# A change to a kernel

A Trainium2 kernel in Tile for eight cores. Each change is traced through the code before it is run; then its result is given, and at the end why.

## The inputs

From the reference program:

~~~python
kernel_name = 'mk_flamingo_gated_d1_seqx_r4_ec1fc5'
~~~

The reference program's inputs, by name, type and shape, before any split over the cores:

~~~text
x: bfloat16 [32, 256, 256]
ctx_1024: bfloat16 [32, 77, 256]
g_xattn: bfloat16 [1]
g_ffn: bfloat16 [1]
L0_xattn_ln_g: bfloat16 [256]
L0_xattn_ln_b: bfloat16 [256]
L0_xattn_w_in: bfloat16 [1024, 256]
L0_xattn_wp_w1: bfloat16 [128, 256]
L0_xattn_wp_b1: bfloat16 [128]
L0_xattn_wp_ln_g: bfloat16 [128]
L0_xattn_wp_ln_b: bfloat16 [128]
L0_xattn_wp_w2: bfloat16 [3, 128]
L0_xattn_wp_b2: bfloat16 [3]
L0_xattn_w_out: bfloat16 [256, 1024]
L0_xattn_b_out: bfloat16 [256]
L0_ffn_Wq: bfloat16 [256, 256]
L0_ffn_Wk: bfloat16 [256, 256]
L0_ffn_Wv: bfloat16 [256, 256]
L0_ffn_Wo: bfloat16 [256, 256]
L0_ffn_Wff: bfloat16 [256, 256]
~~~

## The kernel

This version passes the check below.

~~~python
import contextlib
import numpy as np
import concourse.bass as bass
from concourse import mybir
from concourse.libnrt import (
    PhysicalAddress,
    get_dma_mask_from_physical,
    logical_to_physical_core_id,
)
BF = mybir.dt.bfloat16
F32 = mybir.dt.float32
I32 = mybir.dt.int32
ALU = mybir.AluOpType
ACT = mybir.ActivationFunctionType
AX = mybir.AxisListType
NB = 4
M = 77
H = 8
NTOK = 8192.0
NCTX = 32.0 * 77.0
CH = ("core_a", "core_b", "hbm")
def input_shard_spec():
    return {
        "x": (CH, None, None),
        "ctx_1024": (CH, None, None),
    }
def _const_table():
    t = np.zeros((128, 400), np.float32)
    eye = np.eye(128, dtype=np.float32)
    t[:, 0:128] = eye
    t[:, 128:256] = eye - 1.0 / 128.0
    t[:, 256:384] = 1.0 - eye
    p = np.arange(128)
    odd = (p // 16) % 2
    t[:, 388] = 1.0
    t[:, 390] = (1 - odd) / 16.0
    t[:, 391] = odd / 16.0
    t[:, 392] = p % 32 == 16
    t[:, 393] = p % 32 == 0
    t[:, 394] = 1 - odd
    t[:, 395] = odd
    t[77, 387] = 1.0
    t[:, 388] = 1.0
    return t
def _send_to_rank0(tc, cc, dst_of_rank, src, sem, acquire):
    for arm in tc.SwitchCoreId([mybir.EngineType.Pool], n=256):
        rank = arm.logical % 8
        if rank == 0:
            cc.wait_inc(sem, acquire[1], acquire=[acquire[0]])
            continue
        root = logical_to_physical_core_id(
            arm.logical - rank, arm.node_id_4 & 1, trn_type="TRN2"
        )
        pa = PhysicalAddress.from_phys(root, node_id=arm.node_id_4)
        mask = get_dma_mask_from_physical(arm.pa.phys, root)
        engines = [e for e in range(16) if mask >> e & 1][:8]
        cc.remote_dma(
            dst_of_rank(rank),
            src,
            remote_sem=sem,
            pid=pa.pnc,
            routing_id=arm.pa.rid,
            dma_engine_mask=sum(1 << e for e in engines),
        )
def kernel(tc, ins, outs):
    nc = tc.nc
    V, S, G, T = nc.vector, nc.scalar, nc.gpsimd, nc.tensor
    out = outs[0]
    x, ctx = ins["x"], ins["ctx_1024"]
    table = nc.inline_tensor(_const_table(), name="ctab")
    with contextlib.ExitStack() as es:
        cp = es.enter_context(tc.sbuf_pool(name="const", bufs=1))
        wk = es.enter_context(tc.sbuf_pool(name="work", bufs=2))
        psA = es.enter_context(tc.psum_pool(name="psA", bufs=2))
        psB = es.enter_context(tc.psum_pool(name="psB", bufs=4))
        dr = es.enter_context(tc.tile_pool(name="dr", bufs=1, space=bass.MemoryType.DRAM))
        def big():
            return psA.tile([128, 1024], F32, name="big")
        def mm():
            return psB.tile([128, 512], F32, name="mm")
        def st():
            return mm()
        def q4(name, shape, dt=BF):
            return wk.tile(shape, dt, name=name, tag="q4", bufs=14)
        gat = cp.tile([128, NB, 8, 512], BF, name="gat")
        g8 = cp.tile([128, 8, 2, 260], BF, name="g8")
        cc = es.enter_context(
            tc.collective(
                replica_groups=[list(range(8))],
                shared_outs=[gat[:], g8[:]],
                sems=1 + NB,
            )
        )
        pid = nc.sync.partition_id()
        xs = cp.tile([128, NB, 2, 256], BF, name="xs")
        ctab = cp.tile([128, 400], F32, name="ctabs")
        gb = cp.tile([128, 2, 256], BF, name="gb")
        cx = cp.tile([M, NB, 256], BF, name="cx")
        nc.sync.dma_start(out=xs[:, 0:2], in_=x[0:2].rearrange("b (p j) d -> p b j d", j=2))
        nc.scalar.dma_start(out=xs[:, 2:4], in_=x[2:4].rearrange("b (p j) d -> p b j d", j=2))
        nc.sync.dma_start(out=cx[:], in_=ctx.rearrange("b m d -> m b d"))
        nc.scalar.dma_start(out=gb[:, 0, :], in_=ins["L0_xattn_ln_g"][:].partition_broadcast(128))
        nc.scalar.dma_start(out=gb[:, 1, :], in_=ins["L0_xattn_ln_b"][:].partition_broadcast(128))
        nc.sync.dma_start(out=ctab[:], in_=table[:, :])
        win = q4("win", [128, H, 256])
        nc.sync.dma_start(out=win[:], in_=ins["L0_xattn_w_in"].rearrange("(h d) k -> d h k", h=H))
        wout = q4("wout", [128, 2, 1024])
        nc.sync.dma_start(out=wout[:], in_=ins["L0_xattn_w_out"].rearrange("(o p) k -> p o k", o=2))
        gg = cp.tile([128, 2], BF, name="gg")
        G.dma_start(out=gg[:, 0:1], in_=ins["g_xattn"][:].partition_broadcast(128))
        G.dma_start(out=gg[:, 1:2], in_=ins["g_ffn"][:].partition_broadcast(128))
        w1 = cp.tile([128, 256], BF, name="w1")
        nc.sync.dma_start(out=w1[:], in_=ins["L0_xattn_wp_w1"][:, :])
        wqkv = cp.tile([128, 3, 2, 256], BF, name="wqkv")
        for i, n in enumerate(("Wq", "Wk", "Wv")):
            nc.sync.dma_start(out=wqkv[:, i], in_=ins["L0_ffn_" + n].rearrange("(k p) c -> p k c", k=2))
        wof = cp.tile([128, 2, 512], BF, name="wof")
        nc.sync.dma_start(out=wof[:, :, 0:256], in_=ins["L0_ffn_Wo"].rearrange("(k p) c -> p k c", k=2))
        wff = cp.tile([128, 2, 256], BF, name="wff")
        nc.sync.dma_start(out=wff[:], in_=ins["L0_ffn_Wff"].rearrange("(k p) c -> p k c", k=2))
        wpr = cp.tile([8, 3, 128], BF, name="wpr")
        for i, n in enumerate(("wp_b1", "wp_ln_g", "wp_ln_b")):
            nc.sync.dma_start(out=wpr[:, i], in_=ins["L0_xattn_" + n][:].partition_broadcast(8))
        w2 = cp.tile([8, 3, 128], BF, name="w2")
        nc.sync.dma_start(out=w2[:], in_=ins["L0_xattn_wp_w2"][:, :].partition_broadcast(8))
        b2 = cp.tile([8, 3], BF, name="b2")
        nc.sync.dma_start(out=b2[:], in_=ins["L0_xattn_wp_b2"][:].partition_broadcast(8))
        bo = cp.tile([128, 256], BF, name="bo")
        nc.sync.dma_start(out=bo[:], in_=ins["L0_xattn_b_out"][:].partition_broadcast(128))
        cpow = cp.tile([128, 2, 32], F32, name="cpow")
        V.memset(cpow[:, 0], -0.5)
        V.memset(cpow[:, 1], 0.5)
        ones_b = cp.tile([128, 1], BF, name="ones_b")
        V.memset(ones_b[:], 1.0)
        mean_b = cp.tile([128, 1], BF, name="mean_b")
        V.memset(mean_b[:], 1.0 / 128.0)
        ones8 = cp.tile([8, 128], F32, name="ones8")
        V.memset(ones8[:], 1.0)
        y = cp.tile([128, NB * 2, 258], BF, name="y")
        G.memset(y[:, :, 256:258], 1.0)
        pay = cp.tile([128, 2, 260], BF, name="pay")
        G.memset(pay[:], 0.0)
        tg = cp.tile([128, 2], F32, name="tg")
        def rsqrt(o, i, col=0):
            p, n = o.shape[0], o.shape[1]
            G.tensor_tensor(o, i, cpow[0:p, col, 0:n], op=ALU.pow)
        def ln_stats(xin, ntile, rows, double, tagn):
            mv = wk.tile([128, 4, 2], F32, name="mv", tag=tagn + "mv")
            bs = wk.tile([128, 4, 6], F32, name="bs", tag=tagn + "bs")
            for t in range(ntile):
                V.bn_stats(bs[0:rows, t], xin[:, t, :])
            for t in range(ntile):
                V.bn_aggr(mv[0:rows, t], bs[0:rows, t])
            rs = wk.tile([128, 4], F32, name="rs", tag=tagn + "rs")
            vv = wk.tile([128, 4], F32, name="vv", tag=tagn + "vv")
            if double:
                V.tensor_scalar(vv[0:rows, 0:ntile], mv[0:rows, 0:ntile, 1], 1.0 + 1e-5, 1e-10, op0=ALU.mult, op1=ALU.add)
            else:
                V.tensor_scalar(vv[0:rows, 0:ntile], mv[0:rows, 0:ntile, 1], 1e-5, None, op0=ALU.add)
            rsqrt(rs[0:rows, 0:ntile], vv[0:rows, 0:ntile])
            return mv, rs
        def ln_apply(o, xin, ntile, rows, mv, rs):
            for t in range(ntile):
                V.tensor_scalar(o[:, t, :], xin[:, t, :], mv[0:rows, t, 0:1], rs[0:rows, t : t + 1], op0=ALU.subtract, op1=ALU.mult)
        def ln_apply_act(o, xin, ntile, rows, mv, rs, tagn):
            nb = wk.tile([128, 4], F32, name="nb", tag=tagn + "nb")
            V.scalar_tensor_tensor(nb[0:rows, 0:ntile], mv[0:rows, 0:ntile, 0], -1.0, rs[0:rows, 0:ntile], op0=ALU.mult, op1=ALU.mult)
            for t in range(ntile):
                S.activation(o[:, t, :], xin[:, t, :], ACT.Identity, scale=rs[0:rows, t : t + 1], bias=nb[0:rows, t : t + 1])
        fill = cp.tile([128, 512], BF, name="fill")
        V.memset(fill[:], 0.0)
        def warm(p, n):
            for _ in range(n):
                T.matmul(p[:, 0:512], fill[:, 0:128], fill[:], start=True, stop=True)
        def keep(n, pool=mm):
            warm(pool(), n)
        cb = cp.tile([128, 384], BF, name="cb")
        G.tensor_copy(cb[:], ctab[:, 0:384])
        ident = cb[:, 0:128]
        tmat = cb[:, 0:256]
        offd = cb[:, 256:384]
        e77, ones_f = (ctab[:, c : c + 1] for c in (387, 388))
        qmask, qone, kmask = ([ctab[:, c + e : c + e + 1] for e in range(2)] for c in (390, 392, 394))
        S.activation(tg[:], gg[:], ACT.Tanh)
        xst = []
        for g in range(2):
            xg = xs[:, 2 * g : 2 * g + 2].rearrange("p b j d -> p (b j) d")
            xst.append((xg, ln_stats(xg, 4, 128, True, "l1")))
        wT = cp.tile([128, 2, H, 128], BF, name="wT")
        wcT = cp.tile([128, 2, H, 128], BF, name="wcT")
        wbar = cp.tile([128, 2, H], BF, name="wbar")
        def w_in_part(k, q):
            for c in range(2):
                h0 = 4 * q + 2 * c
                p = mm()
                for i in range(2):
                    T.matmul(p[:, i * 256 : i * 256 + 256], win[:, h0 + i, k * 128 : k * 128 + 128], tmat, start=True, stop=True)
                pv = p[:].rearrange("p (i c) -> p i c", i=2)
                S.copy(wT[:, k, h0 : h0 + 2], pv[:, :, 0:128])
                S.copy(wcT[:, k, h0 : h0 + 2], pv[:, :, 128:256])
        yh = [q4("yh", [128, 4, 256]) for g in range(2)]
        yc = cp.tile([M, NB, 256], BF, name="yc")
        ych = q4("ych", [M, NB, 256])
        cps = big()
        warm(cps, 16)
        def y_scale(g):
            yb = y[:, 4 * g : 4 * g + 4, 0:256]
            V.tensor_tensor(yh[g][:], yh[g][:], gb[:, 0:1, :].to_broadcast([128, 4, 256]), op=ALU.mult)
            V.tensor_tensor(yb, yh[g][:], gb[:, 1:2, :].to_broadcast([128, 4, 256]), op=ALU.add)
        def cov(g):
            for t in range(4 * g, 4 * g + 4):
                for mh in range(2):
                    T.matmul(cps[:, mh * 512 : mh * 512 + 257], y[:, t, mh * 128 : mh * 128 + 128], y[:, t, 0:257], start=(t == 0), stop=(t == 7))
        with tc.high_priority():
            ln_apply(yh[0], xst[0][0], 4, 128, *xst[0][1])
            ln_apply_act(yh[1], xst[1][0], 4, 128, *xst[1][1], "l1")
            y_scale(0)
            cov(0)
            y_scale(1)
            cov(1)
            cst = ln_stats(cx, NB, M, False, "lc")
            ln_apply_act(ych, cx, NB, M, *cst, "lc")
            V.tensor_tensor(ych[:], ych[:], gb[0:M, 0:1, :].to_broadcast([M, NB, 256]), op=ALU.mult)
            V.tensor_tensor(yc[:], ych[:], gb[0:M, 1:2, :].to_broadcast([M, NB, 256]), op=ALU.add)
            ps = st()
            for k in range(2):
                for b in range(NB):
                    T.matmul(ps[:, k : k + 1], yc[:, b, k * 128 : k * 128 + 128], ones_b[0:M], start=(b == 0), stop=(b == NB - 1))
            S.copy(pay[:, :, 0:257], cps[:].rearrange("p (a b) -> p a b", a=2)[:, :, 0:257])
            S.copy(pay[:, :, 257], ps[:, 0:2])
            inc = cc.remote_dma_broadcast_einops(
                g8[:].rearrange("p r a b -> p r (a b)"), pay[:].rearrange("p a b -> p (a b)"), remote_sem=cc.sems[0], repeat="R p f -> S p R f"
            )
            cc.wait_inc(cc.sems[0], inc, acquire=[g8[:]])
        w_in_part(0, 0)
        w_in_part(0, 1)
        w_in_part(1, 0)
        w_in_part(1, 1)
        ps = st()
        for k in range(2):
            for h in range(H):
                T.matmul(ps[:, k * 8 + h : k * 8 + h + 1], win[:, h, k * 128 : k * 128 + 128], mean_b[:], start=True, stop=True)
        S.copy(wbar[:].rearrange("p k h -> p (k h)"), ps[:, 0:16])
        def y_transposed(b):
            yT = wk.tile([128, 2, 256], BF, name="yT", bufs=4)
            p = psB.tile([128, 2, 256], BF, name="trp2", tag="mm")
            for k in range(2):
                for j in range(2):
                    T.transpose(p[:, k, j * 128 : j * 128 + 128], y[:, 2 * b + j, k * 128 : k * 128 + 128], ident)
            V.tensor_copy(yT[:], p[:])
            return yT
        yTs = [y_transposed(0), y_transposed(1)]
        ycT = cp.tile([128, 2, NB, M], BF, name="ycT")
        ycp = psB.tile([128, 2, NB, 128], BF, name="ycp", tag="mm")
        for b in range(NB):
            for k in range(2):
                T.transpose(ycp[:, k, b, 0:M], yc[:, b, k * 128 : k * 128 + 128], ident[0:M, 0:M])
        V.tensor_copy(ycT[:], ycp[:, :, :, 0:M])
        def stats_in(ps, rows, n, tagn):
            sq = wk.tile([128, 2, 32], F32, name="hsq", tag=tagn + "a")
            V.tensor_copy(sq[0:rows, :, 0:n], ps[0:rows, 0 : 2 * n].rearrange("p (a n) -> p a n", a=2))
            return sq
        def head_stats(sq, rows, n, rinv, ratio, tagn):
            nt = wk.tile([128, 3, 32], F32, name="nwt", tag=tagn + "c")
            y0, a, c = (nt[0:rows, k, 0:n] for k in range(3))
            i = sq[0:rows, 0, 0:n]
            t = wk.tile([128, 2, 32], F32, name="hst", tag=tagn + "b")
            t0, t1 = t[0:rows, 0, 0:n], t[0:rows, 1, 0:n]
            V.tensor_scalar(a.bitcast(I32), i.bitcast(I32), 1, None, op0=ALU.logical_shift_right)
            V.tensor_tensor(t0, sq[0:rows, 1, 0:n], sq[0:rows, 1, 0:n], op=ALU.mult)
            V.tensor_scalar(y0.bitcast(I32), a.bitcast(I32), -1, 0x5F3759DF, op0=ALU.mult, op1=ALU.add)
            V.scalar_tensor_tensor(t0, t0, -128.0, i, op0=ALU.mult, op1=ALU.add)
            V.scalar_tensor_tensor(a, y0, -0.5, y0, op0=ALU.mult, op1=ALU.mult)
            V.tensor_scalar(t0, t0, 1.0 / 127.0, 0.0, op0=ALU.mult, op1=ALU.max)
            V.tensor_tensor(c, a, i, op=ALU.mult)
            V.tensor_scalar(t1, t0, 1.0, None, op0=ALU.add)
            V.scalar_tensor_tensor(y0, c, 1.5, y0, op0=ALU.add, op1=ALU.mult)
            V.reciprocal(t1, t1)
            V.scalar_tensor_tensor(a, y0, -0.5, y0, op0=ALU.mult, op1=ALU.mult)
            V.tensor_scalar(t0, t0, 1.0, 2.0, op0=ALU.min, op1=ALU.mult)
            V.tensor_tensor(c, a, i, op=ALU.mult)
            V.tensor_tensor(ratio, t0, t1, op=ALU.mult)
            V.scalar_tensor_tensor(rinv, c, 1.5, y0, op0=ALU.add, op1=ALU.mult)
        fq, sqqs, mix, rqd = {}, {}, {}, {}
        def query(b, q, sq_on_act):
            if q == 0:
                fq[b] = q4("fq", [128, H, 256])
                sqqs[b] = q4("sqq", [128, H, 256])
            for c in range(2):
                h0 = q * 4 + c * 2
                f, s = fq[b][:, h0 : h0 + 2, :], sqqs[b][:, h0 : h0 + 2, :]
                p = mm()
                for i in range(2):
                    for k in range(2):
                        T.matmul(p[:, i * 256 : i * 256 + 256], wT[:, k, h0 + i], yTs[b][:, k], start=(k == 0), stop=(k == 1))
                S.copy(f.rearrange("p h n -> p (h n)"), p[:])
                V.tensor_tensor(s, f, f, op=ALU.mult)
        def query_norms(ps, b):
            c0 = (b % 2) * 16
            for j in range(2):
                for h in range(H):
                    c = c0 + h * 2 + j
                    T.matmul(ps[:, c : c + 1], sqqs[b][:, h, j * 128 : j * 128 + 128], ones_b[:], start=True, stop=True)
                for k in range(2):
                    T.matmul(ps[:, 32 + c0 : 48 + c0].rearrange("p (h j) -> p j h", j=2)[:, j], yTs[b][:, k, j * 128 : j * 128 + 128], wbar[:, k], start=(k == 0), stop=(k == 1))
        def query_stats(ps, g):
            rr = wk.tile([128, 64], BF, name="rr")
            sq = stats_in(ps, 128, 32, "hq")
            head_stats(sq, 128, 32, rr[:, 0:32], rr[:, 32:64], "hq")
            return rr
        def query_rows(rr, g):
            pt = psB.tile([64, 128], BF, name="rrp", tag="mm")
            T.transpose(pt[:], rr[:], ident)
            rT = wk.tile([64, 128], BF, name="rT")
            V.tensor_copy(rT[:], pt[:])
            d = dr.tile([64, 128], BF, name=f"rqd{g}")
            nc.sync.dma_start(out=d[:, :], in_=rT[:])
            for i in range(2):
                b = 2 * g + i
                rqd[b] = q4("rqb", [M, H, 256])
                nc.sync.dma_start(out=rqd[b][:], in_=d[16 * i : 16 * i + 16, :].flatten().rearrange("(h n) -> h n", h=H).partition_broadcast(M))
                mix[b] = q4("mix", [78, H, 256])
                nc.sync.dma_start(out=mix[b][77:78], in_=d[32 + 16 * i : 48 + 16 * i, :].flatten().rearrange("(o h n) -> o h n", o=1, h=H))
        fkT = cp.tile([128, H, NB, 78], BF, name="fkT")
        sqks = []
        def keys(hp):
            p = big()
            for i in range(2):
                for k in range(2):
                    T.matmul(p[:, i * 512 : i * 512 + NB * M], wT[:, k, 2 * hp + i], ycT[:, k].rearrange("p b m -> p (b m)"), start=(k == 0), stop=(k == 1))
            S.copy(
                fkT[:, 2 * hp : 2 * hp + 2, :, 0:M],
                p[:].rearrange("p (i c) -> p i c", i=2)[:, :, 0 : NB * M].rearrange("p i (b m) -> p i b m", b=NB),
            )
            if hp % 2 == 1:
                s = q4("sqk", [128, H // 2, NB, M])
                sl = fkT[:, 2 * hp - 2 : 2 * hp + 2, :, 0:M]
                V.tensor_tensor(s[:], sl, sl, op=ALU.mult)
                sqks.append(s)
        rkA = cp.tile([78, 32], F32, name="rkA")
        G.memset(rkA[:], 0.0)
        kr = cp.tile([M, 32], BF, name="kr")
        def key_norms():
            ps = st()
            for b in range(NB):
                for h in range(H):
                    T.matmul(ps[0:M, b * 8 + h : b * 8 + h + 1], sqks[h // 4][:, h % 4, b], ones_b[:], start=True, stop=True)
            for b in range(NB):
                for k in range(2):
                    T.matmul(ps[0:M, 32 + b * 8 : 40 + b * 8], ycT[:, k, b], wbar[:, k], start=(k == 0), stop=(k == 1))
            head_stats(stats_in(ps, M, 32, "hk"), M, 32, rkA[0:M, :], kr[:], "hk")
        def key_sums():
            ps = st()
            for k in range(2):
                for b in range(NB):
                    T.matmul(ps[:, k * 32 + b * 8 : k * 32 + b * 8 + 8], yc[:, b, k * 128 : k * 128 + 128], kr[:, b * 8 : b * 8 + 8], start=True, stop=True)
            us = cp.tile([128, 2, NB, H], BF, name="us")
            S.copy(us[:].rearrange("p k b h -> p (k b h)"), ps[:, 0:64])
            return us
        def key_rows(us):
            ps = st()
            for h in range(H):
                for k in range(2):
                    T.matmul(ps[:, h * 4 : h * 4 + 4], wT[:, k, h], us[:, k, :, h], start=(k == 0), stop=(k == 1))
            S.copy(fkT[:, :, :, 77], ps[:, 0:32].rearrange("p (h b) -> p h b", h=H))
        woT = cp.tile([128, H, 256], BF, name="woT")
        w1T = cp.tile([128, 2, 128], BF, name="w1T")
        def w_out_part(o, q):
            p = psB.tile([128, 4, 128], BF, name="trp", tag="mm")
            for i in range(4):
                h = q * 4 + i
                T.transpose(p[:, i], wout[:, o, h * 128 : h * 128 + 128], ident)
            S.copy(woT[:, q * 4 : q * 4 + 4, o * 128 : o * 128 + 128], p[:])
        def w1_part():
            p = psB.tile([128, 4, 128], BF, name="trp", tag="mm")
            for k in range(2):
                T.transpose(p[:, k], w1[:, k * 128 : k * 128 + 128], ident)
            S.copy(w1T[:], p[:, 0:2])
        def wff_part():
            wo_T = cp.tile([128, 2, 256], BF, name="wo_T")
            p = psB.tile([128, 4, 128], BF, name="trp", tag="mm")
            for r in range(2):
                for c in range(2):
                    T.transpose(p[:, c * 2 + r], wof[:, r, c * 128 : c * 128 + 128], ident)
            S.copy(wo_T[:], p[:].rearrange("p (c r) f -> p c (r f)", c=2))
            p = mm()
            for r in range(2):
                for c in range(2):
                    T.matmul(p[:, r * 256 : r * 256 + 256], wo_T[:, c, r * 128 : r * 128 + 128], wff[:, c], start=(c == 0), stop=(c == 1))
            S.copy(wof[:, :, 256:512], p[:].rearrange("p (r f) -> p r f", r=2))
        cs = cp.tile([128, 2, 260], BF, name="cs")
        qkg = cp.tile([128, 2, H], BF, name="qkg")
        h1 = cp.tile([8, 128], F32, name="h1")
        hbs = cp.tile([8, 6], F32, name="hbs")
        hmv = cp.tile([8, 4], F32, name="hmv")
        l3 = cp.tile([8, 3, 128], F32, name="l3")
        lg = cp.tile([8, 4], F32, name="lg")
        we = cp.tile([8, 8], F32, name="we")
        aw = cp.tile([8, 2], F32, name="aw")
        dA = cp.tile([8, 2, 8], F32, name="dA")
        ab = cp.tile([78, 2, 8], F32, name="ab")
        sc = cp.tile([78, NB, 8], F32, name="sc")
        pq = cp.tile([128, H], F32, name="pq")
        ss = cp.tile([8, 2], F32, name="ss")
        dec = cp.tile([8, 1], F32, name="dec")
        def covariance_sum():
            csum = big()
            for a in range(2):
                for r in range(8):
                    T.matmul(csum[:, a * 512 : a * 512 + 260], ident, g8[:, r, a], start=(r == 0), stop=(r == 7))
            S.copy(cs[:], csum[:].rearrange("p (a b) -> p a b", a=2)[:, :, 0:260])
        def global_means():
            ps = st()
            for h in range(H):
                for k in range(2):
                    T.matmul(ps[:, 2 * h : 2 + 2 * h], wT[:, k, h], cs[:, k, 256:258], start=(k == 0), stop=(k == 1))
            V.tensor_scalar(qkg[:, 0], ps[:, 0:16].rearrange("p (h c) -> p c h", c=2)[:, 0], 1.0 / NTOK, None, op0=ALU.mult)
            V.tensor_scalar(qkg[:, 1], ps[:, 0:16].rearrange("p (h c) -> p c h", c=2)[:, 1], 1.0 / NCTX, None, op0=ALU.mult)
            ps = st()
            for k in range(2):
                T.matmul(ps[0:8, 0:128], qkg[:, k], w1T[:, k], start=(k == 0), stop=(k == 1))
            V.tensor_tensor(h1[:], ps[0:8, 0:128], wpr[:, 0], op=ALU.add)
        cw = q4("cw", [128, 2, 1024])
        fm = q4("fm", [128, 2, H, 128])
        def corr_left(mh):
            p = big()
            for c in range(2):
                for k in range(2):
                    T.matmul(p[:, c * 512 : c * 512 + 512], cs[:, k, mh * 128 : mh * 128 + 128], wcT[:, k, c * 4 : c * 4 + 4].rearrange("p h d -> p (h d)"), start=(k == 0), stop=(k == 1))
            S.copy(cw[:, mh], p[:])
        def corr_right():
            p = big()
            for h in range(H):
                for k in range(2):
                    T.matmul(p[:, h * 128 : h * 128 + 128], wcT[:, k, h], cw[:, k, h * 128 : h * 128 + 128], start=(k == 0), stop=(k == 1))
            V.scalar_tensor_tensor(fm[:, 0], p[:].rearrange("p (h d) -> p h d", h=H), 1.0 / NTOK, offd.unsqueeze(1).to_broadcast([128, H, 128]), op0=ALU.mult, op1=ALU.mult)
            V.tensor_tensor(fm[:, 1], fm[:, 0], fm[:, 0], op=ALU.mult)
        def corr_norm():
            ps = st()
            for h in range(H):
                T.matmul(ps[:, h : h + 1], fm[:, 1, h], ones_b[:], start=True, stop=True)
            V.tensor_copy(pq[:], ps[:, 0:8])
            ps = st()
            T.matmul(ps[0:8, 0:1], pq[:], ones_f, start=True, stop=True)
            V.tensor_copy(ss[:, 0:1], ps[0:8, 0:1])
            rsqrt(ss[:, 1:2], ss[:, 0:1], 1)
            S.activation(dec[:], ss[:, 1:2], ACT.Exp, scale=-5.0 / 16384.0)
        def mlp_steps():
            yield V.bn_stats(hbs[:], h1[:])
            yield V.bn_aggr(hmv[:, 0:2], hbs[:])
            yield V.tensor_scalar(hmv[:, 2:3], hmv[:, 1:2], 1e-5, None, op0=ALU.add)
            rsqrt(hmv[:, 3:4], hmv[:, 2:3])
            yield
            yield V.tensor_scalar(h1[:], h1[:], hmv[:, 0:1], hmv[:, 3:4], op0=ALU.subtract, op1=ALU.mult)
            yield V.tensor_tensor(h1[:], h1[:], wpr[:, 1], op=ALU.mult)
            yield V.tensor_tensor(h1[:], h1[:], wpr[:, 2], op=ALU.add)
            yield V.scalar_tensor_tensor(l3[:], h1[:].unsqueeze(1).to_broadcast([8, 3, 128]), 0.0, w2[:], op0=ALU.max, op1=ALU.mult)
            yield V.tensor_reduce(lg[:, 0:3], l3[:], axis=AX.X, op=ALU.add)
            yield V.tensor_tensor(lg[:, 0:3], lg[:, 0:3], b2[:], op=ALU.add)
            yield V.tensor_reduce(lg[:, 3:4], lg[:, 0:3], axis=AX.X, op=ALU.max, negate=True)
            S.activation(we[:, 0:3], lg[:, 0:3], ACT.Exp, bias=lg[:, 3:4], accum_out=we[:, 3:4])
            yield
            yield V.reciprocal(we[:, 4:5], we[:, 3:4])
            yield V.tensor_tensor(we[:, 4:5], we[:, 4:5], tg[0:8, 0:1], op=ALU.mult)
        def head_scales():
            V.scalar_tensor_tensor(aw[:, 0:1], we[:, 1:2], dec[:], we[:, 0:1], op0=ALU.mult, op1=ALU.add)
            V.tensor_copy(aw[:, 1:2], we[:, 2:3])
            V.tensor_scalar(aw[:], aw[:], we[:, 4:5], None, op0=ALU.mult)
            for c in range(2):
                V.tensor_scalar(dA[:, c], ctab[0:8, 0:8], aw[:, c : c + 1], None, op0=ALU.mult)
            ps = st()
            T.matmul(ps[:, 0:16], ones8[:], dA[:].rearrange("p a b -> p (a b)"), start=True, stop=True)
            V.tensor_copy(ab[:].rearrange("p a b -> p (a b)"), ps[0:78, 0:16])
            V.tensor_tensor(sc[:], rkA[:].rearrange("p (b h) -> p b h", b=NB), ab[:, 0:1, :].to_broadcast([78, NB, 8]), op=ALU.mult)
            V.scalar_tensor_tensor(sc[:], ab[:, 1:2, :].to_broadcast([78, NB, 8]), e77[0:78], sc[:], op0=ALU.mult, op1=ALU.add)
        def similarity(b, q):
            for c in range(2):
                p = mm()
                h0 = q * 4 + c * 2
                for i in range(2):
                    T.matmul(p[0:M, i * 256 : i * 256 + 256], fkT[:, h0 + i, b, 0:M], fq[b][:, h0 + i], start=True, stop=True)
                V.tensor_tensor(mix[b][0:M, h0 : h0 + 2], p[0:M, :].rearrange("p (h n) -> p h n", h=2), rqd[b][:, h0 : h0 + 2], op=ALU.mult)
        vz = [cp.tile([128, 2, 16, 32], BF, name=f"vz{i}") for i in range(2)]
        G.tensor_scalar(bo[:], bo[:], tg[:, 0:1], None, op0=ALU.mult)
        for b in range(NB):
            G.tensor_tensor(xs[:, b], xs[:, b], bo[:].unsqueeze(1).to_broadcast([128, 2, 256]), op=ALU.add)
        for i in range(2):
            G.memset(vz[i][:], 0.0)
        w1_part()
        with tc.high_priority(400):
            covariance_sum()
            corr_left(0)
            corr_left(1)
            global_means()
            corr_right()
            corr_norm()
            for _ in mlp_steps():
                pass
        query(0, 0, False)
        query(0, 1, False)
        for hp in range(4):
            keys(hp)
        query(1, 0, True)
        query(1, 1, False)
        qn0 = mm()
        query_norms(qn0, 0)
        query_norms(qn0, 1)
        rr0 = query_stats(qn0, 0)
        query_rows(rr0, 0)
        key_norms()
        yTs.append(y_transposed(2))
        yTs.append(y_transposed(3))
        query(2, 0, True)
        query(2, 1, True)
        us = key_sums()
        with tc.high_priority(200):
            head_scales()
        query(3, 0, True)
        query(3, 1, True)
        key_rows(us)
        qn1 = mm()
        query_norms(qn1, 2)
        query_norms(qn1, 3)
        rr1 = query_stats(qn1, 1)
        query_rows(rr1, 1)
        w_out_part(0, 0)
        w_out_part(1, 0)
        w_out_part(0, 1)
        w_out_part(1, 1)
        similarity(0, 0)
        similarity(0, 1)
        similarity(1, 0)
        x1s, xls, xlTs, qTs, kTs, vvs, vws = {}, {}, {}, {}, {}, {}, {}
        def attend_values(b, q):
            if q == 0:
                vws[b] = q4("vw", [78, H, 256])
            for c in range(2):
                p = mm()
                h0 = q * 4 + c * 2
                for i in range(2):
                    T.matmul(p[0:78, i * 256 : i * 256 + 256], fkT[:, h0 + i, b], woT[:, h0 + i], start=True, stop=True)
                for i in range(2):
                    S.activation(vws[b][:, h0 + i], p[0:78, i * 256 : i * 256 + 256], ACT.Copy, scale=sc[:, b, h0 + i : h0 + i + 1])
        pos, x1st = {}, {}
        def attend_out(b, j):
            vw = vws[b]
            if j == 0:
                pos[b] = mm()
            for h in range(H):
                T.matmul(pos[b][:, j * 256 : j * 256 + 256], mix[b][:, h, j * 128 : j * 128 + 128], vw[:, h], start=(h == 0), stop=(h == H - 1))
        def residual(b):
            x1 = cp.tile([128, 2, 256], BF, name=f"x1_{b}")
            V.tensor_tensor(x1[:], pos[b][:].rearrange("p (j d) -> p j d", j=2), xs[:, b], op=ALU.add)
            x1s[b] = x1
            xls[b] = ln_stats(x1, 2, 128, False, "l2")
        def attend_norm(b):
            xl = wk.tile([128, 2, 256], BF, name="xl")
            ln_apply(xl, x1s[b], 2, 128, *xls[b])
            xlTs[b] = xl
        def attend_transposed(b):
            xl = xlTs[b]
            xlT = wk.tile([128, 2, 256], BF, name="xlT")
            p = psB.tile([128, 2, 256], BF, name="trp2", tag="mm")
            for k in range(2):
                for j in range(2):
                    T.transpose(p[:, k, j * 128 : j * 128 + 128], xl[:, j, k * 128 : k * 128 + 128], ident)
            S.copy(xlT[:], p[:])
            xlTs[b] = xlT
        prj = {}
        def project_mm(b, i):
            xlT = xlTs[b]
            p = prj[b, i] = mm()
            for m in range(2):
                for k in range(2):
                    if i < 2:
                        T.matmul(p[:, m * 256 : m * 256 + 256], wqkv[:, i, k, m * 128 : m * 128 + 128], xlT[:, k], start=(k == 0), stop=(k == 1))
                    else:
                        T.matmul(p[:, m * 256 : m * 256 + 256], xlT[:, k, m * 128 : m * 128 + 128], wqkv[:, 2, k], start=(k == 0), stop=(k == 1))
        def project_out(b, i):
            p = prj[b, i]
            if i == 2:
                vvs[b] = cp.tile([128, 2, 256], BF, name=f"vv{b}")
                S.copy(vvs[b][:].rearrange("p j n -> p (j n)"), p[:])
                return
            dst = (qTs, kTs)[i][b] = cp.tile([128, 2, 2, 256], BF, name=f"{'qk'[i]}T{b}")
            for e in range(2):
                o = dst[:, e].rearrange("p m n -> p (m n)")
                if i == 0:
                    V.tensor_scalar(o, p[:], qmask[e], qone[e], op0=ALU.mult, op1=ALU.add)
                else:
                    V.tensor_scalar(o, p[:], kmask[e], None, op0=ALU.mult)
        Es, t1s, pzs, wzs, r1s = {}, {}, {}, {}, {}
        scs = {}
        def scores(b, m, e):
            for g in range(2):
                p = scs[b, m, e, g] = big()
                for kt in range(2):
                    for ii in range(2):
                        i = 2 * g + ii
                        T.matmul(
                            p[:, ii * 512 + kt * 256 : ii * 512 + kt * 256 + 256],
                            kTs[b][32 * i : 32 * i + 32, e, m, kt * 128 : kt * 128 + 128],
                            qTs[b][32 * i : 32 * i + 32, e, m, :],
                            start=True,
                            stop=True,
                        )
        def exps(b, m, e):
            et = Es[b, m, e] = q4("E", [128, 4, 2, 256])
            for g in range(2):
                S.activation(et[:, 2 * g : 2 * g + 2].rearrange("p i k n -> p (i k n)"), scs[b, m, e, g][:], ACT.Exp)
        def fold(b, m, e):
            if e == 0:
                t1s[b, m] = wk.tile([128, 2, 8, 128], BF, name="t1")
            ev = Es[b, m, e][:].rearrange("p i k n -> p (i k) n")
            V.tensor_tensor(t1s[b, m][:, e], ev[:, :, 0:128], ev[:, :, 128:256], op=ALU.add)
        prs = {}
        rsums = cp.tile([128, NB, 2, 16], F32, name="rsums")
        good = cp.tile([128, NB], F32, name="good")
        flags = cp.tile([1, NB], I32, name="flags")
        def check(b0, b1):
            n = (b1 - b0) * 32
            rs = rsums[:, b0:b1].rearrange("p b m g -> p (b m g)")
            ok = wk.tile([128, 3 * 32], F32, name="ok")
            V.tensor_scalar(ok[:, 0:n], rs, 1e-30, None, op0=ALU.is_gt)
            V.scalar_tensor_tensor(ok[:, 0:n], rs, 1e30, ok[:, 0:n], op0=ALU.is_lt, op1=ALU.mult, accum_out=good[:, b0 : b0 + 1])
            p = mm()
            T.matmul(p[0:1, 0:1], good[:, b0 : b0 + 1], ones_f, start=True, stop=True)
            V.tensor_scalar(flags[:, b0 : b0 + 1], p[0:1, 0:1], 128.0 * n - 0.5, None, op0=ALU.is_lt)
        def guarded(b0, b1):
            engines = tuple(getattr(mybir.EngineType, e) for e in ("PE", "Activation", "DVE", "Pool"))
            flag = nc.values_load(
                flags[0:1, b0 : b0 + 1], engines, min_val=0, max_val=1, skip_runtime_bounds_check_because="a comparison result, only tested against zero"
            )
            ef = [q4("E", [128, 4, 2, 256]) for _ in range(2)]
            zt = wk.tile([128, 2, 256], BF, name="zT")
            with tc.If(flag != 0, preferred_fallthrough_block=False):
                for b in range(b0, b1):
                    for m in range(2):
                        for e in range(2):
                            scores(b, m, e)
                            et = Es[b, m, e] = ef[e]
                            for g in range(2):
                                p = scs[b, m, e, g][:].rearrange("p (c n) -> p c n", n=256)
                                nm = wk.tile([128, 4], F32, name="nm", bufs=1)
                                V.tensor_reduce(nm[:], p, axis=AX.X, op=ALU.max, negate=True)
                                for c in range(4):
                                    k = e * 8 + g * 4 + c
                                    S.activation(et[:, 2 * g + c // 2, c % 2], p[:, c], ACT.Exp, bias=nm[:, c : c + 1], accum_out=rsums[:, b, m, k : k + 1])
                        values(b, m)
                        attn_out(b, m)
                    ffn_in(b, zt)
                    for j in range(2):
                        ffn_mm(b, j)
                        ffn_norms(b, j)
                        ffn_keep(b, j)
                    ffn_scale0(b)
                    ffn_scale(b)
        def row_sums(b, m):
            t1 = t1s[b, m][:].rearrange("p e g n -> p (e g) n")
            pr = prs[b, m] = mm()
            for c in range(4):
                T.matmul(pr[:], ident, t1[:, :, c * 32 : c * 32 + 32], start=(c == 0), stop=(c == 3))
        def values(b, m):
            vzb = vz[b % 2]
            rs = rsums[:, b, m]
            if (b, m) in prs:
                V.tensor_reduce(rs, prs.pop((b, m))[:].rearrange("p (g c) -> p g c", c=32), axis=AX.X, op=ALU.add)
            rm = wk.tile([128, 2, 4, 2], F32, name="rin")
            V.reciprocal(rm[:].rearrange("p m i k -> p (m i k)"), rs)
            for e in range(2):
                V.tensor_tensor(
                    vzb[:, :, m * 8 : m * 8 + 8].rearrange("p k (i e) (f c) -> p k e i f c", e=2, f=2)[:, :, e, :, e, :],
                    vvs[b][:].rearrange("p k (m i e c) -> p m e k i c", m=2, i=4, e=2)[:, m, e],
                    rm[:, e].rearrange("p i k -> p k i").unsqueeze(3).to_broadcast([128, 2, 4, 16]),
                    op=ALU.mult,
                )
        def attn_out(b, m):
            vzb = vz[b % 2]
            if m == 0:
                pzs[b] = mm()
            for e in range(2):
                for kt in range(2):
                    for i in range(4):
                        T.matmul(
                            pzs[b][32 * i : 32 * i + 32, m * 256 : m * 256 + 256],
                            vzb[:, kt, m * 8 + 2 * i + e],
                            Es[b, m, e][:, i, kt],
                            start=(e == 0 and kt == 0),
                            stop=(e == 1 and kt == 1),
                        )
        zTs, pws = {}, {}
        def ffn_in(b, zt=None):
            zTs[b] = zt or wk.tile([128, 2, 256], BF, name="zT")
            V.tensor_copy(zTs[b][:].rearrange("p m n -> p (m n)"), pzs[b][:])
        def ffn_mm(b, j):
            p = pws[b, j] = mm()
            for m in range(2):
                T.matmul(p[:], zTs[b][:, m, j * 128 : j * 128 + 128], wof[:, m], start=(m == 0), stop=(m == 1))
        def ffn_norms(b, j):
            if b not in r1s:
                r1 = wk.tile([128, 4, 2], F32, name="r1", bufs=4)
                nsq = wk.tile([128, 2, 2], F32, name="nsq", bufs=4)
                r1s[b] = (r1, nsq)
                wzs[b] = wk.tile([128, 2, 256], BF, name="wz", bufs=4)
            for c in range(2):
                scr = wk.tile([128, 256], BF, name="scr")
                S.activation(scr[:], pws[b, j][:, c * 256 : c * 256 + 256], ACT.Square, accum_out=r1s[b][1][:, c, j : j + 1])
        def ffn_keep(b, j):
            V.tensor_copy(wzs[b][:, j], pws[b, j][:, 256:512])
        def ffn_scale0(b):
            r1, nsq = r1s[b]
            V.tensor_scalar(r1[:, 0], nsq[:, 0], 1e-24, None, op0=ALU.max)
            rsqrt(r1[:, 1], r1[:, 0])
        def ffn_scale(b):
            r1, nsq = r1s[b]
            V.tensor_tensor(r1[:, 2], nsq[:, 1], r1[:, 1], op=ALU.mult)
            V.tensor_tensor(r1[:, 2], r1[:, 2], r1[:, 1], op=ALU.mult)
            V.tensor_scalar(r1[:, 2], r1[:, 2], 1e-24, None, op0=ALU.max)
            rsqrt(r1[:, 3], r1[:, 2])
        def ffn_gelu(b):
            r1, _ = r1s[b]
            V.tensor_tensor(r1[:, 0], r1[:, 1], r1[:, 3], op=ALU.mult)
            x2 = x1s[b]
            for j in range(2):
                ge = wk.tile([128, 256], BF, name="ge")
                S.activation(ge[:], wzs[b][:, j], ACT.Gelu, scale=r1[:, 0, j : j + 1])
                V.scalar_tensor_tensor(x2[:, j], ge[:], tg[:, 1:2], x1s[b][:, j], op0=ALU.mult, op1=ALU.add)
        def deliver(b):
            x2 = x1s[b]
            _send_to_rank0(
                tc, cc, lambda r, b=b: gat[:, b, r], x2[:].rearrange("p j d -> p (j d)"), cc.sems[1 + b], (gat[:, b], 7 * 8)
            )
            with tc.If(pid == 0):
                nc.sync.dma_start(out=out[b].rearrange("(p j) d -> p (j d)", j=2), in_=x2[:].rearrange("p j d -> p (j d)"))
                nc.sync.dma_start(
                    out=out.rearrange("(r c) (p j) d -> c p r (j d)", c=NB, j=2)[b][:, 1:8], in_=gat[:, b, 1:8]
                )
        slots = {}
        def at(t, f, *args):
            slots.setdefault(t, []).append((f, args))
        s0 = [9, 13, 17, 21]
        p0 = [0, 2, 6, 10]
        idx = [(m, e) for m in range(2) for e in range(2)]
        for b in range(NB):
            for i, (m, e) in enumerate(idx):
                at(s0[b] + 1 + i, exps, b, m, e)
        for b in range(NB):
            t = s0[b]
            for m in range(2):
                at(t + 5 + 2 * m, values, b, m)
                at(t + 6 + 2 * m, attn_out, b, m)
                at(t + 4 + 2 * m, row_sums, b, m)
            for i, (m, e) in enumerate(idx):
                at(t + 2 + i, fold, b, m, e)
        at(0, similarity, 1, 1)
        for b in (2, 3):
            at(p0[b] - 3, similarity, b, 0)
            at(p0[b] - 2, similarity, b, 1)
        for b in range(NB):
            t = p0[b]
            at(t + 3, attend_out, b, 1)
            at(t + 2, attend_out, b, 0)
            at(t + 6, attend_transposed, b)
            for i in range(3):
                at(t + 7, project_mm, b, i)
            at(t, attend_values, b, 0)
            at(t + 1, attend_values, b, 1)
            at(t + 4, residual, b)
            at(t + 5, attend_norm, b)
            for i in range(3):
                at(t + 8, project_out, b, i)
        at(4, wff_part)
        for b in range(NB):
            t = s0[b]
            at(t + 9, ffn_in, b)
            for j in range(2):
                at(t + 10, ffn_mm, b, j)
                at(t + 11, ffn_norms, b, j)
            at(t + 11, ffn_keep, b, 0)
            at(t + 11, ffn_keep, b, 1)
            at(t + 11, ffn_scale0, b)
            at(t + 12, ffn_scale, b)
        for b in range(NB):
            for i, (m, e) in enumerate(idx):
                at(s0[b] + i, scores, b, m, e)
        at(s0[2] + 8, check, 0, 3)
        at(s0[3] + 8, check, 3, 4)
        at(30, guarded, 0, 3)
        at(34, guarded, 3, 4)
        for b in range(3):
            at(30, ffn_gelu, b)
            at(30, deliver, b)
        at(34, ffn_gelu, 3)
        at(34, deliver, 3)
        for t in sorted(slots):
            for f, args in slots[t]:
                f(*args)
~~~

## The check

Each version is built for the chip and then run in the instruction-level simulator with its race detector on. The run must end, and the outputs must be finite and agree with the reference within bounds. A version can fail by a data race, a semaphore race, a deadlock, NaN or inf, wrong values, a read of memory that it has not written, or a refusal by the build. The simulator fills memory that was never written with NaN and refuses most reads of bytes that still belong to an earlier tile. Tile gives a tile its slot at its first write; tiles of one tag take their slots in the order in which the code first writes them, while other ready work may be reordered; a deadlock over slots is found when the kernel is built.

## Change 1, to the kernel above

~~~diff
--- before.py
+++ after.py
@@ -631,10 +631,10 @@
             flag = nc.values_load(
                 flags[0:1, b0 : b0 + 1], engines, min_val=0, max_val=1, skip_runtime_bounds_check_because="a comparison result, only tested against zero"
             )
-            ef = [q4("E", [128, 4, 2, 256]) for _ in range(2)]
-            zt = wk.tile([128, 2, 256], BF, name="zT")
-            with tc.If(flag != 0, preferred_fallthrough_block=False):
-                for b in range(b0, b1):
+            ef = [t[:].rearrange("p k h d -> p (k h d)").rearrange("p (i k n) -> p i k n", i=4, k=2) for t in (wT, wcT)]
+            zt = woT[:, 0:2]
+            for b in range(b0, b1):
+                with tc.If(flag != 0, preferred_fallthrough_block=False):
                     for m in range(2):
                         for e in range(2):
                             scores(b, m, e)
@@ -690,8 +690,8 @@
                         )
         zTs, pws = {}, {}
         def ffn_in(b, zt=None):
-            zTs[b] = zt or wk.tile([128, 2, 256], BF, name="zT")
-            V.tensor_copy(zTs[b][:].rearrange("p m n -> p (m n)"), pzs[b][:])
+            zTs[b] = zt if zt is not None else wk.tile([128, 2, 256], BF, name="zT")
+            V.tensor_copy(zTs[b][:, :, :].rearrange("p m n -> p (m n)"), pzs[b][:])
         def ffn_mm(b, j):
             p = pws[b, j] = mm()
             for m in range(2):
@@ -724,7 +724,11 @@
             for j in range(2):
                 ge = wk.tile([128, 256], BF, name="ge")
                 S.activation(ge[:], wzs[b][:, j], ACT.Gelu, scale=r1[:, 0, j : j + 1])
-                V.scalar_tensor_tensor(x2[:, j], ge[:], tg[:, 1:2], x1s[b][:, j], op0=ALU.mult, op1=ALU.add)
+                if b < 3:
+                    G.tensor_scalar(ge[:], ge[:], tg[:, 1:2], None, op0=ALU.mult)
+                    G.tensor_tensor(x2[:, j], ge[:], x1s[b][:, j], op=ALU.add)
+                else:
+                    V.scalar_tensor_tensor(x2[:, j], ge[:], tg[:, 1:2], x1s[b][:, j], op0=ALU.mult, op1=ALU.add)
         def deliver(b):
             x2 = x1s[b]
             _send_to_rank0(
@@ -785,11 +789,11 @@
                 at(s0[b] + i, scores, b, m, e)
         at(s0[2] + 8, check, 0, 3)
         at(s0[3] + 8, check, 3, 4)
-        at(30, guarded, 0, 3)
+        at(s0[3] + 5, guarded, 0, 3)
         at(34, guarded, 3, 4)
         for b in range(3):
-            at(30, ffn_gelu, b)
-            at(30, deliver, b)
+            at(s0[3] + 5, ffn_gelu, b)
+            at(s0[3] + 5, deliver, b)
         at(34, ffn_gelu, 3)
         at(34, deliver, 3)
         for t in sorted(slots):
~~~

### Trace

1. The diff, hunk by hunk.
- `guarded`: the two `q4("E")` tiles and the `zT` tile give way to views of `wT`, `wcT` and `woT[:, 0:2]`. One `tc.If` over all blocks becomes one per block.
- `ffn_in`: `zt or ...` becomes a test against `None`, and the indexing becomes `[:, :, :]`.
- `ffn_gelu`: for b < 3, the gating product and the add move to GpSimd, on `ge`, `tg` and `x1`.
- Schedule: `guarded(0, 3)`, `ffn_gelu` and `deliver` for b = 0..2 move from slot 30 to `s0[3] + 5`.

2. Views. `wT` is `[128, 2, H, 128]`, or 2·8·128 = 2048 elements per partition. The target `i=4, k=2, n=256` is also 2048. `woT[:, 0:2]` is `[128, 2, 256]`, the shape of `zT`. `et[:, 2 * g + c // 2, c % 2]` and `Es[...][:, i, kt]` index a 4-D access pattern, as they did a tile. The shapes agree.

3. Do later readers still need the borrowed weights? `wT` is read by `query`, `keys`, `key_rows` and `global_means`, and `wcT` by `corr_left` and `corr_right`. All of these are written before the slot loop. `woT` is read by `attend_values`, last at `p0[3] + 1` = 11. Nothing original reads them after slot 26, so clobbering them inside a taken branch harms no weight reader.

4. Operands of the GpSimd pair. `ge` and `x1` are bf16 SBUF tiles and `tg[:, 1:2]` is an fp32 SBUF scalar pointer. The Trainium skill's PSUM page bars GpSimd from PSUM, and no operand here is in PSUM. Tile orders `ge` from the ScalarE write to the Pool read and write, then the Pool read. Legal.

5. Slot arithmetic. `s0 = [9, 13, 17, 21]`, so the new slot is 21 + 5 = 26. Entries for block 0 (t = 9): `ffn_in` 18, `ffn_mm` 19, norms, keep and scale0 20, `ffn_scale` 21. Block 1 (t = 13): 22, 23, 24, 25. Block 2 (t = 17): `ffn_in` 26, `ffn_mm` 27, `ffn_norms`, `ffn_keep` and `ffn_scale0` 28, `ffn_scale` 29. `check(0, 3)` is at 17 + 8 = 25, after `values(2, 1)` at 24, so the flags cover blocks 0 to 2 correctly.

6. Order inside slot 26, by insertion: `values(3, 0)`, `fold(3, 1, 1)`, `ffn_in(2)`, `guarded(0, 3)`, then gelu and deliver for 0, 1, 2. Blocks 0 and 1 have finished their FFN by 21 and 25. Block 2 has only its `zT`; the calls at 27 to 29 have not been traced.

7. Question: does `ffn_gelu(2)` in slot 26 stop on a missing dictionary key? `guarded` runs its Python body for b = 2 while tracing: `ffn_mm(b, j)`, `ffn_norms(b, j)`, `ffn_keep(b, j)`, and both scales. `if b not in r1s:` is true for b = 2, so `r1s[2]` and `wzs[2]` are created inside the `tc.If`. The lookup succeeds and tracing continues.

8. Question: who writes those bytes at run time? The body executes only under `flag != 0`. The flag comes from `is_lt` of the count against `128.0 * n - 0.5`. When all row sums lie between 1e-30 and 1e30 the count is 128·96 = 12288, not below 12287.5, so the flag is 0. The fallback serves sums outside that range; with the flag at 0 nothing in the branch executes.

9. Following that path for block 2. `wz` has `bufs=4`, and blocks 0, 1, 2, 3 take one slot each; `r1` and `nsq` likewise. Block 2 therefore takes a fresh third slot with no earlier holder. `ffn_gelu(2)` begins with `V.tensor_tensor(r1[:, 0], r1[:, 1], r1[:, 3], op=ALU.mult)`. Columns 1 and 3 are written only by `rsqrt` in `ffn_scale0` and `ffn_scale`, whose unconditional calls come at 28 and 29, later in program order. Tile tracks dependences in traced order, so those later writes become writes after the read and cannot supply it. `ACT.Gelu` on `wzs[2][:, j]` has the same gap: `ffn_keep(2, j)` comes at 28. With the branch skipped, both reads touch bytes never written.

10. The first trips for contrast: for b = 0, `r1s[0]` and `wzs[0]` were created and written unconditionally at slots 20 and 21, before 26. For b = 1 this happened at 24 and 25. Those gelus read valid data, so the fault is confined to block 2.

11. A second fault on the same block: `guarded` rebinds `zTs[2]` to the `woT` view after `ffn_in(2)` wrote the real `zT`. `ffn_mm(2, j)` at 27 then multiplies `woT` contents. Its result reaches only `wzs[2]` and `r1s[2]`, which nobody reads afterwards, since `deliver(2)` was traced at 26. This adds no earlier symptom.

12. Block 3 beside the moved branch. `values(3, 0)` precedes `guarded`, and `attn_out(3, 0)` follows at 27 and reads `vz[1]`. A taken branch would rewrite `vz[1]` through `values(1, m)`; with the flag at 0 it does not. `scores(3)` and `exps(3)` are traced by slot 25, and `guarded(3, 4)` at 34 follows `ffn_scale(3)` at 33. On the skipped path block 3 is sound.

13. PSUM slots at the branch: `prs[3, 0]` was read by `values(3, 0)` and `pzs[2]` by `ffn_in(2)` just before, so no `mm` tile is held open across it. No slot cycle shows.

14. Forecast. The unwritten read in step 9 occurs on every schedule in which the fallback is skipped. It precedes the stale `zTs[2]` of step 11, whose product is never delivered. The fault is a read of `r1` and `wz` of block 2 before any executed write. NaN in block 2 of the output would be its consequence, so the kind is a read of never-written memory, with NaN the nearest alternative label.

Verdict before the run: it reads memory that it has not written, or goes out of bounds (chance of passing: 3 in 100).

### Result

The version read memory that it had not written, or went out of bounds.

~~~text
concourse.bass_interp.WorkerFailure: Worker process crashed during simulation: 1 (exit code 1), 2 (exit code 1), 3 (exit code 1), 4 (exit code 1), 5 (exit code 1), 6 (exit code 1), 7 (exit code 1), 8 (exit code 1)
Worker 1 raised RuntimeError: Attempt to read data for sbuf tensor r1_2264 (id: 249) accessed memory that's uninitialized
(The other workers' errors are in this exception's `raised`, and on stderr.)
~~~

## Trying a fix

Step 9 found this fault. The message's `r1_2264` is likely block 2's `r1`: the moved `ffn_gelu(2)` reads its columns 1 and 3 in slot 26, while their executed writers run in slots 28 and 29. A repair must deliver block 2 after slot 29; `vz[1]` must survive a taken branch, as step 12 notes.

~~~diff
--- before.py
+++ after.py
@@ -647,6 +647,6 @@
                                     k = e * 8 + g * 4 + c
                                     S.activation(et[:, 2 * g + c // 2, c % 2], p[:, c], ACT.Exp, bias=nm[:, c : c + 1], accum_out=rsums[:, b, m, k : k + 1])
-                        values(b, m)
-                        attn_out(b, m)
+                        values(b, m, 0)
+                        attn_out(b, m, 0)
                     ffn_in(b, zt)
                     for j in range(2):
@@ -661,6 +661,6 @@
             for c in range(4):
                 T.matmul(pr[:], ident, t1[:, :, c * 32 : c * 32 + 32], start=(c == 0), stop=(c == 3))
-        def values(b, m):
-            vzb = vz[b % 2]
+        def values(b, m, z=None):
+            vzb = vz[b % 2 if z is None else z]
             rs = rsums[:, b, m]
             if (b, m) in prs:
@@ -675,6 +675,6 @@
                     op=ALU.mult,
                 )
-        def attn_out(b, m):
-            vzb = vz[b % 2]
+        def attn_out(b, m, z=None):
+            vzb = vz[b % 2 if z is None else z]
             if m == 0:
                 pzs[b] = mm()
@@ -788,11 +788,14 @@
             for i, (m, e) in enumerate(idx):
                 at(s0[b] + i, scores, b, m, e)
-        at(s0[2] + 8, check, 0, 3)
+        at(s0[2] + 8, check, 0, 2)
+        at(s0[2] + 8, check, 2, 3)
         at(s0[3] + 8, check, 3, 4)
-        at(s0[3] + 5, guarded, 0, 3)
+        at(s0[3] + 5, guarded, 0, 2)
+        at(s0[2] + 13, guarded, 2, 3)
         at(34, guarded, 3, 4)
         for b in range(3):
-            at(s0[3] + 5, ffn_gelu, b)
-            at(s0[3] + 5, deliver, b)
+            t = s0[3] + 5 if b < 2 else s0[2] + 13
+            at(t, ffn_gelu, b)
+            at(t, deliver, b)
         at(34, ffn_gelu, 3)
         at(34, deliver, 3)
~~~

Blocks 0 and 1 finish by slots 21 and 25 and still go out in 26; block 2 finishes in 29 and goes out in 30, its `zTs[2]` no longer rebound early. Each guard reads a flag that its own check wrote. Fallbacks use `vz[0]`, idle after `attn_out(2, 1)` in slot 25, so block 3's `vz[1]` survives. New risks are a third flag load, one more `mm` tile in slot 25, and faults hidden in the views or the GpSimd pair. Chance of passing: 80 in 100.

The patched version passed the check.

The run confirms the cure for the path it took: block 2's gelu now follows its executed writers (not run on a chip). "A repair must deliver block 2 after slot 29" is too strong, since the writers could move earlier instead. The patch gives up the early delivery of block 2. Nothing shows that a fallback body ran, so the `vz[0]` hunks are not proven, nor is any hunk alone.

## Why change 1 failed

The rule is from the code: a write in an arm that is not taken initializes nothing, though tracing that arm fills the Python dictionaries. Before the change, `guarded` and `ffn_gelu` stood in slot 30, behind every unconditional write of block 2's tiles.

A chip would be harmed (not run): by the code block 2's scale, and its `wz`, would come from leftover SBUF bytes, and `deliver(2)` sends the result.

The trace in hindsight. The forecast was right, and steps 7 to 9 decided it. Step 11 is false where it says of `wzs[2]` and `r1s[2]` "which nobody reads afterwards": `ffn_scale0(2)` and `ffn_scale(2)` read `nsq` and `r1` back at 28 and 29, though no delivered value depends on that. The patched version still rebinds `zTs[2]`, but harmlessly, since `ffn_mm(2, j)` at 27 precedes `guarded(2, 3)` at 30. The `vz[1]` rewrite of step 12 is absent too, since by the code the fallbacks write `vz[0]`; that path is not shown to have run.

To carry over. When a consumer and a conditional fallback are moved earlier in a slot schedule, check for every block that, on every path to the consumer, an executed write of what it reads still comes first. A fallback that creates the same Python-side tiles lets the build succeed while the skipped arm leaves them unwritten.
